# Normalised multi-query attention with rotary positions plus a top-8 expert layer

A Trainium2 kernel in raw Bass, and a series of changes to it. Each change is traced through the code, then its result is given.

The attention part is a list of named steps: `PROLOGUE`, then one window of eight slots per batch (`FIRST_PLAN`, `PLAN` in a loop, `LAST_PLAN`), then `EPILOGUE`. Each compute engine walks the same list in the same order and does its own share of each step. PE fills three PSUM banks, `ring`, in turn; `ring_full` counts the fills, ScalarE or VectorE reads a bank out and raises `ring_taken`, and PE waits for that count before it uses the bank again. Slot `u` prepares pairs ahead (`S`, `m`, `qT`, `qmT`), finishes pairs behind (`pv`, `turn`, `div`), prepares the next batch through `PREPARE` and finishes the previous one through `FINISH`. Other buffers are guarded by their own counting semaphores, and the normalised input and the attention result are spilled to DRAM for the expert part that follows.

## The inputs

The reference program's inputs, by name, type and shape:

~~~text
L0_attn_x: float32 [4, 512, 256]
L0_attn_w_attn: float32 [256, 288]
L0_attn_w_out: float32 [256, 256]
L0_ffn_gate_kernel: float32 [256, 32]
L0_ffn_gate_proj: float32 [32, 256, 96]
L0_ffn_up_proj: float32 [32, 256, 96]
L0_ffn_down_proj: float32 [32, 96, 256]
~~~

## The kernel

This version passes the check below. Parts that the changes do not touch are left out, as marked.

~~~python
from contextlib import ExitStack
import numpy as np
import concourse.bass as bass
from concourse import mybir
F32 = mybir.dt.float32
F32R = mybir.dt.float32r
BF16 = mybir.dt.bfloat16
FP16 = mybir.dt.float16
ALU = mybir.AluOpType
ACT = mybir.ActivationFunctionType
AX = mybir.AxisListType
P = 128
NB, T, D = 4, 512, 256
BLK = T // P
DC = D // P
H, HD = 16, 16
HALF = HD // 2
NQK = (H + 1) * HD
NQKV = (H + 2) * HD
E, M, TOPK = 32, 96, 8
NPROJ = NQKV + E
HID = E * M
NCH = HID // P
GE = 4
GH = GE * M
GC = GH // P
NG = E // GE
HS = 64
KS = 3 * HD
KM = KS + 2
PAIRS = H // 2
VW = 32
SCALE = HD ** -0.5
EPS = 1e-5
RINGS = 3
RING_OFF = ("norm", "xn", "rope", "split", "route", "exp", "pv", "m", "div", "next")
def prologue_steps():
    steps = ["norm", "xn", "xT0", "xT1", "proj0", "proj1", "proj2", "proj3", "rope0", "rope1", "rope2", "split0",
             "kT", "qT0", "qT1"]
    steps += [f"S0.{s}" for s in range(2 * BLK)] + ["m0", "split1", "qT2", "route0"]
    steps += [f"S1.{s}" for s in range(2 * BLK)]
    steps.insert(steps.index("S1.5"), "qmT0")
    for n in (1, 2, 3):
        steps.insert(steps.index(f"S1.{2 * n}"), f"route{n}")
    return [(0, name) for name in steps + ["wT", "next"]]
PREPARE = {(0, 1): ["norm"], (0, 5): ["xn"], (1, 3): ["xT0", "xT1"], (1, 6): ["proj0", "proj1"], (2, 3): ["proj2", "proj3"],
           (2, 5): ["rope0"], (2, 7): ["rope1"], (3, 2): ["rope2"], (3, 1): ["route0"], (3, 4): ["route1"],
           (3, 6): ["route2"], (4, 1): ["route3"], (4, 2): ["split0"], (5, 3): ["wT"], (5, 7): ["kT"],
           (6, 6): ["split1"]}
FINISH = {(1, 6): ["oT0"], (1, 7): ["oT1"], (2, 6): ["out0"], (3, 6): ["out1"]}
def window_plan(first=False, last=False):
    def pair(u):
        return u // PAIRS, u % PAIRS
    slots = []
    for u in range(PAIRS):
        (ds, ps), (dq, pq), (dm, pm), (dp, pp), (dt, pt) = (pair(u + n) for n in (2, 3, 1, -1, -2))
        at = {0: [(0, "exp0"), (0, "exp1")], 1: [(dp, f"pv{pp}.0")], 2: [(dt, f"turn{pt}")],
              3: [(0, "exp2"), (0, "exp3"), (dt, f"div{pt}")], 4: [(dm, f"qmT{pm}")], 5: [(dp, f"pv{pp}.1")], 7: [(dq, f"qT{pq}")]}
        steps = []
        for n in range(2 * BLK):
            before = at.get(n, []) if n in (0, 3) else []
            if n == 0:
                before = [(dm, f"m{pm}")] + before
            steps += before + [(ds, f"S{ps}.{n}")] + ([] if before else at.get(n, []))
            steps += [(1, name) for name in PREPARE.get((u, n), [])]
            steps += [(-1, name) for name in FINISH.get((u, n), [])]
        if u == PAIRS - 1:
            steps.append((1, "next"))
        slots.append([(ahead, name) for ahead, name in steps
                      if not (first and ahead < 0) and not (last and ahead > 0)])
    return slots
def on_ring(name):
    return not name.startswith(RING_OFF)
def ring_order(steps, banks=None):
    order, uses = {}, [0] * RINGS
    for place, step in enumerate(st for st in steps if on_ring(st[1])):
        bank = banks[step][0] if banks else place % RINGS
        order[step] = bank, uses[bank], place
        uses[bank] += 1
    return order, uses
PROLOGUE = prologue_steps()
EPILOGUE = [(-1, name) for name in "turn6 div6 pv7.0 pv7.1 turn7 div7 oT0 oT1 out0 out1".split()]
FIRST_PLAN, PLAN, LAST_PLAN = window_plan(first=True), window_plan(), window_plan(last=True)
ORDER0, USES0 = ring_order(PROLOGUE)
ORDER, USES = ring_order(sum(PLAN, []))
FIRST_ORDER, FIRST_USES = ring_order(sum(FIRST_PLAN, []), ORDER)
LAST_ORDER, LAST_USES = ring_order(sum(LAST_PLAN, []))
END_ORDER, END_USES = ring_order(EPILOGUE)
USED0 = [USES0[i] + FIRST_USES[i] - USES[i] for i in range(RINGS)]
ALL_USES = [USED0[i] + USES[i] * (NB - 1) + LAST_USES[i] + END_USES[i] for i in range(RINGS)]
def program(nc, x, w_attn, w_out, gate_kernel, gate_proj, up_proj, down_proj, cos, sin, ident, sel, out):
    down_rows = down_proj.rearrange("e m d -> (e m) d")
    xT_dram = nc.dram_tensor("xT_spill", (NB, P, 2 * DC * T), F32, kind="Internal").ap()
    acc_dram = nc.dram_tensor("acc_spill", (NB, P, BLK * D), F32, kind="Internal").ap()
    with ExitStack() as ctx:
        def sb(name, shape, dt=F32, where=ctx):
            return where.enter_context(nc.sbuf_tensor(name, shape, dt))
        def psum(name, shape):
            return ctx.enter_context(nc.psum_tensor(name, shape, F32))
        def sems(names):
            return [ctx.enter_context(nc.semaphore(name)) for name in names.split()]
# ... lines 102 to 112 left out
        xs = sb("xs", [P, BLK, D], where=ph1)
        xn = sb("xn", [P, BLK, D], where=ph1)
        bn = sb("bn", [P, BLK, 6], where=ph1)
        mv = sb("mv", [P, BLK, 2], where=ph1)
        veps = sb("veps", [P, BLK], where=ph1)
        rstd = sb("rstd", [P, BLK], where=ph1)
        mhalf = sb("mhalf", [P, BLK], where=ph1)
        xT = sb("xT", [P, 2, DC, T], F32R, ph1)
        qkv = sb("qkv", [P, BLK, NPROJ], where=ph1)
        rot_c = sb("rot_c", [P, BLK, NQK], where=ph1)
        rot_s = sb("rot_s", [P, BLK, NQK], where=ph1)
        qa = sb("qa", [P, BLK, H, HS], where=ph1)
        ka = sb("ka", [P, BLK, 2, HS], where=ph1)
        kT_new = sb("kT_new", [P, T], F32R, ph1)
        kT_cur = sb("kT_cur", [P, T], F32R, ph1)
        v_new = sb("v_new", [P, BLK, VW], where=ph1)
        v_cur = sb("v_cur", [P, BLK, VW], where=ph1)
        qT = sb("qT", [P, 2, T], F32R, ph1)
        qmT = sb("qmT", [P, 2, T], F32R, ph1)
        nmax = sb("nmax", [P, 2, BLK, 2], where=ph1)
        lmax = sb("lmax", [P, BLK], where=ph1)
        ex = sb("ex", [P, BLK, E], where=ph1)
        top8 = sb("top8", [P, BLK, TOPK], where=ph1)
        rest = sb("rest", [P, BLK, E], where=ph1)
        nsum = sb("nsum", [P, BLK], where=ph1)
        nrec = sb("nrec", [P, BLK], where=ph1)
# ... lines 139 to 154 left out
        dT = sb("dT", [P, DC, T])
        acc2 = sb("acc2", [P, BLK, D])
        ring = [psum(f"ring{i}", [P, T]) for i in range(RINGS)]
        sT = [psum(f"sT{i}", [P, 2, T]) for i in range(2)]
        pv = psum("pv", [P, T])
        gate_ps, up_ps, down_ps, wgt_ps, turn_ps = ring, (sT[0][:, 0, :], sT[0][:, 1, :]), sT[1], pv, ring[2]
        consts_in, w_in, wa_hi_done, wo_hi_done, wa_split, wo_split, fixed, identb_done = sems(
            "consts_in w_in wa_hi_done wo_hi_done wa_split wo_split fixed identb_done")
        (waited_apart,) = sems("waited_apart")
        x_in, bn_done, mv_done, veps_done, rstd_done, xn_done, xThi_done, xT_out = sems(
            "x_in bn_done mv_done veps_done rstd_done xn_done xThi_done xT_out")
        ring_full, ring_taken = (sems(" ".join(f"ring_{what}{i}" for i in range(RINGS))) for what in ("full", "taken"))
        rotc_done, rots_done, rot_done, qhi_done, qa_done, khi_done, ka_done, v_done, kT_cur_done, v_cur_done = sems(
            "rotc_done rots_done rot_done qhi_done qa_done khi_done ka_done v_done kT_cur_done v_cur_done")
        lmax_done, lsub_done, ex_done, top8_done, rest_done, nsum_done, nrec_done, selneg_done, wgt_done = sems(
            "lmax_done lsub_done ex_done top8_done rest_done nsum_done nrec_done selneg_done wgt_done")
        w3a_done, w3r_done, w3b_done, w3_done, mhi_done, m_done = sems(
            "w3a_done w3r_done w3b_done w3_done mhi_done m_done")
        (ov_done,) = sems("ov_done")
        sT_full, exp_done, pv_full, pvs_done, orec_done, norm_done, oThi_done = sems(
            "sT_full exp_done pv_full pvs_done orec_done norm_done oThi_done")
        acc_in, acc_out = sems("acc_in acc_out")
        stage_in = sems("stage_in0 stage_in1 stage_in2")
        hi_done, lo_done = sems("hi_done lo_done")
        xT2_in, acc2_in, gate_full, up_full, wps_full, silu_done, gu_done, hid_done, hhi_done, hlo_done = sems(
            "xT2_in acc2_in gate_full up_full wps_full silu_done gu_done hid_done hhi_done hlo_done")
        down_used, dT_done, turn_full, turn_taken, out_done = sems(
            "down_used dT_done turn_full turn_taken out_done")
        PRO = (ORDER0, lambda bank: 0, 0)
        def middle(b, back):
            return ORDER, lambda bank: USES[bank] * b + (USED0[bank] - USES[bank] * back), back
        def win_at(b):
            if isinstance(b, int):
                if b == 0:
                    return (FIRST_ORDER, lambda bank: USES0[bank], 0), PRO
                if b == NB - 1:
                    return (LAST_ORDER, lambda bank: USED0[bank] + USES[bank] * b, 0), middle(b, 1)
                if b == NB:
                    return ((END_ORDER, lambda bank: ALL_USES[bank] - END_USES[bank], 0),)
            return middle(b, 0), middle(b, 1)
        def ring_use(win, ahead, name):
            for order_, before, back in win:
                if (ahead + back, name) in order_:
                    bank, n, _ = order_[ahead + back, name]
                    return bank, before(bank) + n
            raise KeyError(name)
        def ring_wait(eng, which, win, ahead, names, but=None):
            latest = {}
            for name in sorted(names.split(), key=lambda name: next(
                    o[ahead + back, name][2] for o, _, back in win if (ahead + back, name) in o)):
                bank, n = ring_use(win, ahead, name)
                latest[bank] = n
            for bank, n in latest.items():
                if bank != but:
                    eng.wait_ge(which[bank], n + 1)
        def windows(eng, step):
            def window(b, plan):
                for u, steps in enumerate(plan):
                    for ahead, name in steps:
                        step(win_at(b), b, u, b + ahead, ahead, name)
            for ahead, name in PROLOGUE:
                step((PRO,), 0, None, 0, ahead, name)
            window(0, FIRST_PLAN)
            with eng.Fori(1, NB - 1) as b:
                window(b, PLAN)
            window(NB - 1, LAST_PLAN)
            for ahead, name in EPILOGUE:
                step(win_at(NB), NB, None, NB + ahead, ahead, name)
        def wait_apart(eng, semaphore, value):
            eng.wait_ge(semaphore, value)
            eng.sem_inc(waited_apart, 1)
# ... lines 226 to 229 left out
        W_HILO = {"g": (g_hi, g_lo), "u": (u_hi, u_lo), "d": (d_hi, d_lo)}
        def group_at(n):
            kind, g = groups[n]
            raw = stage[:, n % 3, :].rearrange("p (r d) -> p r d", r=GC if kind == "d" else DC)
            if kind == "d":
                return [raw] + [w[:, g * GC:(g + 1) * GC, :] for w in W_HILO[kind]]
            return [raw] + [w[:, :, g * GH:(g + 1) * GH] for w in W_HILO[kind]]
        def rotated(half):
            heads = slice(half * H // 2, (half + 1) * H // 2)
            return rot_c[:].rearrange("p b (h d) -> p b h d", d=HD)[:, :, heads, :], qa[:, :, heads, :]
        block = ctx.enter_context(nc.Block())
        @block.sync
        def _(sp):
            def tok(a, b):
                return a[bass.ds(b, 1), :, :].rearrange("o (b p) d -> p (o b) d", p=P)
            def row(a, b):
                return a[bass.ds(b, 1), :, :].rearrange("o p n -> p (o n)")
            def load_x(j):
                sp.wait_ge(xn_done, BLK * j)
                sp.dma_start(xs[:], tok(x, j)).then_inc(x_in, 16)
# ... lines 250 to 265 left out
            def load_residual(i):
                sp.wait_ge(acc_out, 16 * i)
                sp.dma_start(acc[:], tok(x, i)).then_inc(acc_in, 16)
            def spill_xT(win, j, ahead):
                ring_wait(sp, ring_taken, win, ahead, "xT0 xT1")
                sp.dma_start(row(xT_dram, j), xT[:].rearrange("p a c t -> p (a c t)").bitcast(F32)).then_inc(xT_out, 16)
            def spill_acc(i):
                ring_wait(sp, ring_taken, win_at(i + 1), -1, "out0 out1")
                sp.dma_start(row(acc_dram, i), acc[:].rearrange("p b d -> p (b d)")).then_inc(acc_out, 16)
            sp.dma_start(xs[:], tok(x, 0)).then_inc(x_in, 16)
# ... lines 276 to 305 left out
            def load_batch(b):
                sp.wait_ge(up_full, NCH * b)
                sp.dma_start(xT2[:].rearrange("p a c t -> p (a c t)").bitcast(F32), row(xT_dram, b)).then_inc(xT2_in, 16)
            def load_acc(b):
                sp.wait_ge(out_done, 32 * b)
                sp.dma_start(acc2[:].rearrange("p b d -> p (b d)"), row(acc_dram, b)).then_inc(acc2_in, 16)
            def store(b):
                for half in range(2):
                    sp.wait_ge(turn_taken, 2 * b + half + 1)
                    sp.dma_start(tok(out, b)[:, 2 * half:2 * half + 2, :],
                                 acc2[:, 2 * half:2 * half + 2, :]).then_inc(out_done, 16)
# ... lines 317 to 330 left out
        def _(pool):
# ... lines 332 to 340 left out
            k_both = rc[:, :, H, :].unsqueeze(2).to_broadcast([P, BLK, 2, HD])
            def table(which, lo, hi):
                return cs[:, which, :, lo:hi].unsqueeze(2).to_broadcast([P, BLK, H + 1, hi - lo])
            def step(win, b, u, j, ahead, name):
                if name == "norm":
                    wait_apart(pool, mv_done, BLK * j + BLK)
                    nc.gpsimd.tensor_scalar(veps[:], mv[:, :, 1], EPS, None, ALU.add).then_inc(veps_done, 1)
                    pool.wait_ge(veps_done, j + 1)
                    pool.wait_ge(xn_done, BLK * j)
# ... lines 350 to 352 left out
                elif name == "rope0":
                    ring_wait(pool, ring_taken, win, ahead, "proj0 proj1 proj2 proj3")
                    pool.wait_ge(qhi_done, 4 * j)
                    pool.wait_ge(qa_done, 2 * j)
                    nc.gpsimd.tensor_tensor(rc, xv, table(0, 0, HD), ALU.mult).then_inc(rotc_done, 1)
                elif name == "rope1":
                    nc.gpsimd.tensor_tensor(rs[:, :, :, 0:HALF], xv[:, :, :, HALF:HD], table(1, 0, HALF),
                                            ALU.mult).then_inc(rots_done, 1)
                    nc.gpsimd.tensor_tensor(rs[:, :, :, HALF:HD], xv[:, :, :, 0:HALF], table(1, HALF, HD),
                                            ALU.mult).then_inc(rots_done, 1)
                elif name == "rope2":
                    pool.wait_ge(rotc_done, j + 1)
                    pool.wait_ge(rots_done, 2 * j + 2)
                    nc.gpsimd.tensor_tensor(rot_c[:], rot_c[:], rot_s[:], ALU.add).then_inc(rot_done, 1)
                elif name == "split0" or name == "split1":
                    half = int(name[5:])
                    if half == 0:
                        wait_apart(pool, rot_done, j + 1)
                        nc.gpsimd.tensor_copy(ka[:, :, :, 0:HD].bitcast(F32R), k_both).then_inc(khi_done, 1)
                        nc.gpsimd.tensor_copy(ka[:, :, :, 2 * HD:3 * HD].bitcast(F32R), k_both).then_inc(khi_done, 1)
                        pool.wait_ge(khi_done, 2 * j + 2)
                        nc.gpsimd.tensor_tensor(ka[:, :, :, HD:2 * HD].bitcast(F32R), k_both, ka[:, :, :, 0:HD],
                                                ALU.subtract).then_inc(ka_done, 1)
                    q, parts = rotated(half)
                    pool.wait_ge(qhi_done, 4 * j + 2 * half + 2)
                    nc.gpsimd.tensor_tensor(parts[:, :, :, 2 * HD:3 * HD].bitcast(F32R), q, parts[:, :, :, 0:HD],
                                            ALU.subtract).then_inc(qa_done, 1)
                    if half and u is None:
                        split_wo()
                elif name.startswith("m"):
# ... lines 383 to 388 left out
                    for bank, k in latest.items():
                        pool.wait_ge(ring_taken[bank], k + 1)
                    pool.sem_inc(waited_apart, 1)
                    nc.gpsimd.tensor_copy(m_hi.bitcast(F32R), nmax[:, p % 2, :, :]).then_inc(mhi_done, 1)
# ... lines 393 to 413 left out
            def split_group(n):
                raw, hi, lo = group_at(n)
                pool.wait_ge(hi_done, n + 1)
                nc.gpsimd.tensor_tensor(lo, raw, hi.bitcast(F32), ALU.subtract).then_inc(lo_done, 1)
            def split_wa():
                pool.wait_ge(wa_hi_done, 1)
                nc.gpsimd.tensor_tensor(wa_lo[:], w_raw[:, :, 0:NPROJ], wa_hi[:].bitcast(F32), ALU.subtract).then_inc(wa_split, 1)
            def split_wo():
                pool.wait_ge(wo_hi_done, 1)
                nc.gpsimd.tensor_tensor(wo_lo[:], w_raw[:, :, NPROJ:NPROJ + D], wo_hi[:].bitcast(F32), ALU.subtract).then_inc(wo_split, 1)
            windows(pool, step)
            def hidden_lo(b, c):
                pool.wait_ge(hhi_done, NCH * b + c + 1)
                pool.wait_ge(down_used, NCH * b + max(c - 1, 0))
                nc.gpsimd.tensor_tensor(h_lo[:, c % 2, :], hid[:, c % 2, :], h_hi[:, c % 2, :].bitcast(F32),
                                        ALU.subtract).then_inc(hlo_done, 1)
# ... lines 430 to 441 left out
        def _(act):
            def take(win, ahead, name, dst, src=None):
                bank, n = ring_use(win, ahead, name)
                act.wait_ge(ring_full[bank], n + 1)
                nc.scalar.activation(dst, ring[bank][:] if src is None else src(ring[bank]), ACT.Copy
                                     ).then_inc(ring_taken[bank], 1)
            def step(win, b, u, j, ahead, name):
                if name.startswith("xT"):
# ... lines 450 to 452 left out
                    act.wait_ge(xT_out, 16 * j)
                    nc.scalar.activation(xT[:, 0, c, :], ring[bank][:], ACT.Copy).then_inc(xThi_done, 1)
                elif name.startswith("proj"):
                    k = int(name[4:])
                    if k == 0:
                        act.wait_ge(rot_done, j)
                        act.wait_ge(lsub_done, j)
                        act.wait_ge(v_done, j)
                    take(win, ahead, name, qkv[:, k, :], lambda bank: bank[:, 0:NPROJ])
                elif name == "rope0":
                    ring_wait(act, ring_taken, win, ahead, "proj0 proj1 proj2 proj3")
                    act.wait_ge(v_cur_done, j)
                    act.wait_ge(fixed, 6)
                    nc.scalar.activation(v_new[:, :, 0:HD], qkv[:, :, NQK:NQKV], ACT.Copy).then_inc(v_done, 1)
                elif name.startswith("split"):
                    half = int(name[5:])
                    q, parts = rotated(half)
                    act.wait_ge(rot_done, j + 1)
                    if ahead:
                        ring_wait(act, ring_full, win, 0, f"qmT{(half + 1) * PAIRS // 2 - 1}")
                    for k in range(2):
                        nc.scalar.activation(parts[:, :, :, k * HD:(k + 1) * HD].bitcast(F32R), q, ACT.Copy
                                             ).then_inc(qhi_done, 1)
                elif name == "route0":
                    act.wait_ge(lsub_done, j + 1)
                    nc.scalar.activation(ex[:], ex[:], ACT.Exp).then_inc(ex_done, 1)
                elif name == "kT":
                    act.wait_ge(kT_cur_done, j)
                    take(win, ahead, name, kT_new[:])
                elif name == "wT":
                    take(win, ahead, name, wT3[:, bass.ds(j * T, T)], lambda bank: bank[0:3 * E, 0:T // 2].bitcast(BF16))
                elif name.startswith("qT"):
                    take(win, ahead, name, qT[:, int(name[2:]) % 2, :])
                elif name.startswith("qmT"):
                    take(win, ahead, name, qmT[:, int(name[3:]) % 2, :])
                elif name.startswith("exp"):
                    exp(b, u, int(name[3:]))
                    if isinstance(b, int) and b == 0 and name == "exp3":
                        split_group(u)
                elif name.startswith("pv") and name.endswith(".1"):
                    p = int(name[2:-2])
                    act.wait_ge(pv_full, PAIRS * j + p + 1)
                    nc.scalar.activation(pvs[:, p % 2, :], pv[:], ACT.Copy).then_inc(pvs_done, 1)
                    if p == PAIRS - 1 and not (isinstance(b, int) and b == NB):
                        take_v(b)
                elif name == "next" and u is None:
                    take_v(0)
                elif name.startswith("oT"):
                    ring_wait(act, ring_full, win, ahead, name)
                    nc.scalar.activation(oT[:, 0, int(name[2:]), :], ring[ring_use(win, ahead, name)[0]][:], ACT.Copy
                                         ).then_inc(oThi_done, 1)
            def exp(b, u, kb):
                n = BLK * u + kb
                act.wait_ge(sT_full, BLK * PAIRS * b + n + 1)
                if kb == 0:
                    act.wait_ge(pv_full, max(u - 1, 0) if isinstance(b, int) and b == 0 else
                                PAIRS * b + u - 1)
                nc.scalar.activation(probs[:, u % 2, kb, :, :], sT[n % 2][:], ACT.Exp, scale=SCALE).then_inc(exp_done, 1)
            def take_v(b):
                if isinstance(b, int) and b == 0:
                    act.wait_ge(v_done, 1)
                nc.scalar.activation(v_cur[:], v_new[:], ACT.Copy).then_inc(v_cur_done, 1)
            def split_group(n):
                raw, hi, lo = group_at(n)
                act.wait_ge(stage_in[n % 3], 32 * (n // 3 + 1))
                nc.scalar.activation(hi, raw, ACT.Copy).then_inc(hi_done, 1)
# ... lines 519 to 524 left out
            def silu(b, c):
                act.wait_ge(gate_full, NCH * b + c + 1)
                act.wait_ge(gu_done, NCH * b + max(c - 1, 0))
                nc.scalar.activation(act_g[:, c % 2, :], gate_ps[c % 2][:], ACT.Silu).then_inc(silu_done, 1)
            def hidden_hi(b, c):
                act.wait_ge(hid_done, NCH * b + c + 1)
                act.wait_ge(down_used, NCH * b + max(c - 1, 0))
                nc.scalar.activation(h_hi[:, c % 2, :], hid[:, c % 2, :], ACT.Copy).then_inc(hhi_done, 1)
            def experts(b, split=False):
                for c in range(NCH + 1):
                    if c < NCH:
                        silu(b, c)
                    if c:
                        hidden_hi(b, c - 1)
                        if split and (c - 1) % GC < 2 and (c - 1) // GC + 1 < NG:
                            split_group(order["ud"[(c - 1) % GC], (c - 1) // GC + 1])
                act.wait_ge(down_used, NCH * b + NCH)
                act.wait_ge(turn_full, 2 * b)
                nc.scalar.activation(dT[:, 0, :], down_ps[:, 0, :], ACT.Copy).then_inc(dT_done, 1)
# ... lines 544 to 548 left out
            with act.Fori(1, NB) as b:
                experts(b)
        @block.vector
        def _(dve):
            def step(win, b, u, j, ahead, name):
                if name == "norm":
                    dve.wait_ge(x_in, 16 * j + 16)
                    for k in range(BLK):
                        nc.vector.bn_stats(bn[:, k, :], xs[:, k, :]).then_inc(bn_done, 1)
                    dve.wait_ge(xn_done, BLK * j)
                    wait_apart(dve, bn_done, BLK * j + BLK)
                    for k in range(BLK):
                        nc.vector.bn_aggr(mv[:, k, :], bn[:, k, :]).then_inc(mv_done, 1)
                elif name == "xn":
                    dve.wait_ge(rstd_done, j + 1)
                    for k in range(BLK):
                        nc.vector.tensor_scalar(xn[:, k, :], xs[:, k, :], mv[:, k, 0:1], rstd[:, k:k + 1],
                                                ALU.subtract, ALU.mult).then_inc(xn_done, 1)
                elif name.startswith("xT"):
                    c = int(name[2:])
                    bank, n = ring_use(win, ahead, name)
                    dve.wait_ge(xThi_done, DC * j + c + 1)
                    nc.vector.tensor_tensor(xT[:, 1, c, :], ring[bank][:], xT[:, 0, c, :].bitcast(F32),
                                            ALU.subtract).then_inc(ring_taken[bank], 1)
                elif name == "route0":
                    logits = qkv[:, :, NQKV:NPROJ]
                    ring_wait(dve, ring_taken, win, ahead, "proj0 proj1 proj2 proj3")
                    dve.wait_ge(w3_done, j)
                    nc.vector.tensor_reduce(lmax[:], logits, AX.X, ALU.max).then_inc(lmax_done, 1)
                    dve.wait_ge(lmax_done, j + 1)
                    nc.vector.tensor_tensor(ex[:], logits, lmax[:].unsqueeze(2).to_broadcast([P, BLK, E]),
                                            ALU.subtract).then_inc(lsub_done, 1)
                elif name == "route1":
                    wait_apart(dve, ex_done, j + 1)
                    for k in range(BLK):
                        nc.vector.max(top8[:, k, :], ex[:, k, :]).then_inc(top8_done, 1)
                elif name == "route2":
                    wait_apart(dve, top8_done, BLK * j + BLK)
                    for k in range(BLK):
                        nc.vector.match_replace(out=rest[:, k, :], in_to_replace=top8[:, k, :], in_values=ex[:, k, :],
                                                imm_value=-1.0).then_inc(rest_done, 1)
                    nc.vector.tensor_reduce(nsum[:], top8[:], AX.X, ALU.add, negate=True).then_inc(nsum_done, 1)
                elif name == "route3":
                    dve.wait_ge(nsum_done, j + 1)
                    nc.vector.reciprocal(nrec[:], nsum[:]).then_inc(nrec_done, 1)
                    dve.wait_ge(rest_done, BLK * j + BLK)
                    nc.vector.scalar_tensor_tensor(out=wgt[:], in0=rest[:], scalar=0.0, in1=ex[:], op0=ALU.max,
# ... lines 596 to 600 left out
                elif name.startswith("S"):
# ... lines 602 to 606 left out
                    nc.vector.tensor_reduce(nmax[:, p % 2, s // 2, s % 2:s % 2 + 1], ring[bank][:], AX.X, ALU.max,
                                            negate=True).then_inc(ring_taken[bank], 1)
                elif name.startswith("turn"):
                    p = int(name[4:])
                    bank, n = ring_use(win, ahead, name)
                    if not (isinstance(j, int) and PAIRS * j + p < 2):
                        dve.wait_ge(norm_done, PAIRS * j + p - 1)
                    dve.wait_ge(ring_full[bank], n + 1)
                    sums = ring[bank][:].rearrange("p (b k h v) -> p b h v k", b=BLK, k=2, h=2)
                    for h in range(2):
                        last = nc.vector.tensor_reduce(ov[:, p % 2, :, h, :], sums[:, :, h, 0:HD + 1, :], AX.X, ALU.add)
                        if h == 0:
                            last.then_inc(ov_done, 1)
                    last.then_inc(ring_taken[bank], 1)
                elif name.startswith("div"):
                    p = int(name[3:])
                    dve.wait_ge(ov_done, PAIRS * j + p + 1)
                    ring_wait(dve, ring_taken, win, ahead, f"turn{p}")
                    nc.vector.reciprocal(orec[:, p % 2, :, :], ov[:, p % 2, :, :, HD]).then_inc(orec_done, 1)
                elif name.startswith("oT"):
                    k, bank = int(name[2:]), ring_use(win, ahead, name)[0]
                    dve.wait_ge(oThi_done, DC * j + k + 1)
                    nc.vector.tensor_tensor(oT[:, 1, k, :], ring[bank][:], oT[:, 0, k, :].bitcast(F32),
                                            ALU.subtract).then_inc(ring_taken[bank], 1)
                elif name.startswith("out"):
                    k, bank = int(name[3:]), ring_use(win, ahead, name)[0]
                    if k == 0:
                        dve.wait_ge(acc_in, 16 * j + 16)
                    ring_wait(dve, ring_full, win, ahead, name)
                    at = slice(2 * k, 2 * k + 2)
                    nc.vector.tensor_tensor(acc[:, at, :], ring[bank][:].rearrange("p (b d) -> p b d", b=2), acc[:, at, :],
                                            ALU.add).then_inc(ring_taken[bank], 1)
                elif name == "next":
                    if u is None:
                        ring_wait(dve, ring_taken, win, ahead, "kT")
                    else:
                        dve.wait_ge(sT_full, BLK * PAIRS * j)
                    nc.vector.tensor_copy(kT_cur[:], kT_new[:].bitcast(F32)).then_inc(kT_cur_done, 1)
            windows(dve, step)
            def experts(b):
                for c in range(NCH):
                    k = NCH * b + c
                    dve.wait_ge(silu_done, k + 1)
                    dve.wait_ge(up_full, k + 1)
                    dve.wait_ge(hlo_done, NCH * b + max(c - 1, 0))
                    nc.vector.tensor_tensor(hid[:, c % 2, :], up_ps[c % 2], act_g[:, c % 2, :],
                                            ALU.mult).then_inc(gu_done, 1)
                    dve.wait_ge(gu_done, k + 1)
                    dve.wait_ge(wps_full, k + 1)
                    nc.vector.tensor_tensor(hid[:, c % 2, :], hid[:, c % 2, :], wgt_ps[:], ALU.mult).then_inc(hid_done, 1)
                dve.wait_ge(down_used, NCH * b + NCH)
                dve.wait_ge(turn_full, 2 * b)
                nc.vector.tensor_copy(dT[:, 1, :], down_ps[:, 1, :]).then_inc(dT_done, 1)
                dve.wait_ge(acc2_in, 16 * b + 16)
                for half in range(2):
# ... lines 662 to 669 left out
        def _(pe):
            def three(dst, stat_hi, stat_lo, mov_hi, mov_lo, first, last):
                pe.matmul(dst, stat_hi, mov_hi, start=first, stop=False)
                pe.matmul(dst, stat_hi, mov_lo, start=False, stop=False)
                return pe.matmul(dst, stat_lo, mov_hi, start=False, stop=last)
            def step(win, b, u, j, ahead, name):
# ... lines 676 to 683 left out
                if not (isinstance(n, int) and n == 0):
                    pe.wait_ge(ring_taken[use], n)
                if name.startswith("xT"):
                    c = int(name[2:])
# ... lines 688 to 692 left out
                elif name.startswith("proj"):
                    k = int(name[4:])
                    if k == 0:
                        ring_wait(pe, ring_taken, win, ahead, "xT0 xT1", but=use)
                    if isinstance(j, int) and j == 0:
                        pe.wait_ge(wa_split, 1)
# ... lines 699 to 702 left out
                elif name == "kT":
                    pe.wait_ge(ka_done, j + 1)
                    for k in range(BLK):
                        mm = pe.transpose(bank[:, k * P:(k + 1) * P], ka[:, k, :, :].rearrange("p t s -> p (t s)"), identf[:])
# ... lines 707 to 711 left out
                elif name.startswith("q"):
# ... lines 713 to 716 left out
                    elif p % (PAIRS // 2) == 0:
                        pe.wait_ge(qa_done, 2 * j + 2 * p // PAIRS + 1)
                    for k in range(BLK):
                        mm = pe.transpose(bank[:, k * P:(k + 1) * P],
# ... lines 721 to 732 left out
                elif name.startswith("out"):
                    half = int(name[3:])
                    if half == 0:
                        pe.wait_ge(wo_split, 1)
                        ring_wait(pe, ring_taken, win, ahead, "oT0 oT1", but=use)
                    for k in range(2):
                        at = slice((2 * half + k) * P, (2 * half + k + 1) * P)
                        for c in range(DC):
                            mm = three(bank[:, k * D:(k + 1) * D], oT[:, 0, c, at], oT[:, 1, c, at],
                                       wo_hi[:, c, :], wo_lo[:, c, :], c == 0, c == DC - 1)
                else:
                    p, s = map(int, name[1:].split("."))
                    qb, lo = s // 2, HS * (s % 2)
                    if s == 0:
                        ring_wait(pe, ring_taken, win, ahead, "kT qT0" if p == 0 else f"qT{p}", but=use)
                    mm = pe.matmul(bank[:], qT[lo:lo + KS, p % 2, qb * P:(qb + 1) * P], kT_new[lo:lo + KS, :],
                                   start=True, stop=True, tile_position=(lo, 0))
                mm.then_inc(ring_full[use], 1)
            def scores(win, b, u, kb):
                n = BLK * u + kb
                if kb == 0:
                    ring_wait(pe, ring_taken, win, 0, f"qmT{u}")
                    if u == 0:
                        pe.wait_ge(kT_cur_done, b + 1)
                if not (isinstance(b, int) and BLK * PAIRS * b + n < 2):
                    pe.wait_ge(exp_done, BLK * PAIRS * b + n - 1)
                for h in range(2):
                    lo = HS * h
                    mm = pe.matmul(sT[n % 2][:, h, :], kT_cur[lo:lo + KM, kb * P:(kb + 1) * P], qmT[lo:lo + KM, u % 2, :],
                                   start=True, stop=True, tile_position=(lo, 0))
                mm.then_inc(sT_full, 1)
            def probs_v(b, p, half):
                kbs = (2 * half, 2 * half + 1)
                if half == 0:
# ... lines 767 to 769 left out
                    if p == 0:
                        pe.wait_ge(v_cur_done, b + 1)
                for kb in kbs:
                    for h in range(2):
# ... lines 774 to 779 left out
            def project(b, c, w_hi, w_lo, dst):
                at = slice(c * P, (c + 1) * P)
                for dc in range(DC):
                    mm = three(dst, w_hi[:, dc, at], w_lo[:, dc, at], xT2[:, 0, dc, :], xT2[:, 1, dc, :],
                               dc == 0, dc == DC - 1)
                return mm
            def down(b, c):
                if c == 0:
                    pe.wait_ge(dT_done, 2 * b)
                pe.wait_ge(hlo_done, NCH * b + c + 1)
                pe.wait_ge(lo_done, order["d", c // GC] + 1)
                for dc in range(DC):
                    at = slice(dc * P, (dc + 1) * P)
                    mm = three(down_ps[:, dc, :], d_hi[:, c, at], d_lo[:, c, at], h_hi[:, c % 2, :], h_lo[:, c % 2, :],
                               c == 0, c == NCH - 1)
                mm.then_inc(down_used, 1)
            for bank in range(RINGS):
                pe.wait_ge(ring_taken[bank], ALL_USES[bank])
            def experts(b):
                pe.wait_ge(xT2_in, 16 * b + 16)
# ... lines 800 to 822 left out
_INS = ["L0_attn_x", "L0_attn_w_attn", "L0_attn_w_out", "L0_ffn_gate_kernel", "L0_ffn_gate_proj", "L0_ffn_up_proj",
        "L0_ffn_down_proj"]
def _constants():
    pos = np.float32(10000.0) ** ((np.float32(-2.0) * np.arange(0, HD, 2, dtype=np.float32) - np.float32(1.0)) / np.float32(HD))
    angles = np.arange(T, dtype=np.float32)[:, None] * pos[None, :].astype(np.float32)
    c, s = np.cos(angles).astype(np.float32), np.sin(angles).astype(np.float32)
    def tokens_on_partitions(a):
        return np.ascontiguousarray(a.reshape(BLK, P, HD).transpose(1, 0, 2))
    return {
        "cos": tokens_on_partitions(np.concatenate([c, c], 1)),
        "sin": tokens_on_partitions(np.concatenate([-s, s], 1)),
        "ident": np.eye(P, dtype=np.float32),
        "sel": np.tile(np.repeat(np.eye(E, dtype=np.float16), M, axis=1), (3, 1)),
    }
def kernel(**inputs):
# ... lines 838 to 844 left out
    for name, a in {**given, **_constants()}.items():
        arrays[f"in_{name}_dram"] = a
        args.append(nc.dram_tensor(f"in_{name}_dram", a.shape, _mybir.dt.from_np(a.dtype), kind="ExternalInput").ap())
    out = nc.dram_tensor("out_0_dram", (NB, T, D), _mybir.dt.float32, kind="ExternalOutput").ap()
# ... lines 849 to 852 left out
~~~

## The check

Each version is built for the chip and then run in the instruction-level simulator with its race detector on. The run must end, and the outputs must be finite and agree with the reference within bounds. A version can fail by a data race (a PSUM bank conflict among them), a semaphore race, a deadlock, NaN or inf, wrong values, a read of memory that it has not written, or a refusal by the build. The simulator fills memory that was never written with NaN and refuses most reads of bytes that still belong to an earlier tile.

## Change 1, to the kernel above

~~~diff
--- before.py
+++ after.py
@@ -33,21 +33,22 @@
 SCALE = HD ** -0.5
 EPS = 1e-5
 RINGS = 3
-RING_OFF = ("norm", "xn", "rope", "split", "route", "exp", "pv", "m", "div", "next")
+RING_OFF = ("norm", "xn", "rope", "split", "route", "exp", "pv", "m", "div", "lo",
+            "kS", "next")
 def prologue_steps():
-    steps = ["norm", "xn", "xT0", "xT1", "proj0", "proj1", "proj2", "proj3", "rope0", "rope1", "rope2", "split0",
-             "kT", "qT0", "qT1"]
+    steps = ["norm", "xn", "xT0", "lo.xT0", "xT1", "lo.xT1", "proj0", "proj1", "proj2", "proj3", "rope0", "rope1", "rope2", "split0",
+             "kT", "kS", "qT0", "qT1"]
     steps += [f"S0.{s}" for s in range(2 * BLK)] + ["m0", "split1", "qT2", "route0"]
     steps += [f"S1.{s}" for s in range(2 * BLK)]
     steps.insert(steps.index("S1.5"), "qmT0")
     for n in (1, 2, 3):
         steps.insert(steps.index(f"S1.{2 * n}"), f"route{n}")
     return [(0, name) for name in steps + ["wT", "next"]]
-PREPARE = {(0, 1): ["norm"], (0, 5): ["xn"], (1, 3): ["xT0", "xT1"], (1, 6): ["proj0", "proj1"], (2, 3): ["proj2", "proj3"],
-           (2, 5): ["rope0"], (2, 7): ["rope1"], (3, 2): ["rope2"], (3, 1): ["route0"], (3, 4): ["route1"],
-           (3, 6): ["route2"], (4, 1): ["route3"], (4, 2): ["split0"], (5, 3): ["wT"], (5, 7): ["kT"],
-           (6, 6): ["split1"]}
-FINISH = {(1, 6): ["oT0"], (1, 7): ["oT1"], (2, 6): ["out0"], (3, 6): ["out1"]}
+PREPARE = {(0, 1): ["norm"], (0, 5): ["xn"], (0, 7): ["xT0"], (1, 0): ["lo.xT0"], (1, 3): ["xT1"], (1, 4): ["lo.xT1"],
+           (2, 2): ["proj0"], (2, 5): ["proj1"], (2, 7): ["proj2"], (3, 1): ["proj3"], (3, 2): ["rope0"],
+           (3, 5): ["rope1"], (4, 1): ["rope2"], (4, 3): ["route0"], (4, 5): ["route1", "split0"], (4, 7): ["route2"],
+           (5, 1): ["kT"], (5, 2): ["route3"], (5, 7): ["kS"], (6, 3): ["wT"], (6, 6): ["split1"]}
+FINISH = {(1, 6): ["oT0"], (1, 7): ["lo.oT0"], (2, 3): ["oT1"], (2, 4): ["lo.oT1"], (3, 3): ["out0"], (3, 6): ["out1"]}
 def window_plan(first=False, last=False):
     def pair(u):
         return u // PAIRS, u % PAIRS
@@ -564,9 +565,8 @@
                     for k in range(BLK):
                         nc.vector.tensor_scalar(xn[:, k, :], xs[:, k, :], mv[:, k, 0:1], rstd[:, k:k + 1],
                                                 ALU.subtract, ALU.mult).then_inc(xn_done, 1)
-                elif name.startswith("xT"):
-                    c = int(name[2:])
-                    bank, n = ring_use(win, ahead, name)
+                elif name.startswith("lo.xT"):
+                    c, bank = int(name[5:]), ring_use(win, ahead, name[3:])[0]
                     dve.wait_ge(xThi_done, DC * j + c + 1)
                     nc.vector.tensor_tensor(xT[:, 1, c, :], ring[bank][:], xT[:, 0, c, :].bitcast(F32),
                                             ALU.subtract).then_inc(ring_taken[bank], 1)
@@ -623,8 +623,8 @@
                     dve.wait_ge(ov_done, PAIRS * j + p + 1)
                     ring_wait(dve, ring_taken, win, ahead, f"turn{p}")
                     nc.vector.reciprocal(orec[:, p % 2, :, :], ov[:, p % 2, :, :, HD]).then_inc(orec_done, 1)
-                elif name.startswith("oT"):
-                    k, bank = int(name[2:]), ring_use(win, ahead, name)[0]
+                elif name.startswith("lo.oT"):
+                    k, bank = int(name[5:]), ring_use(win, ahead, name[3:])[0]
                     dve.wait_ge(oThi_done, DC * j + k + 1)
                     nc.vector.tensor_tensor(oT[:, 1, k, :], ring[bank][:], oT[:, 0, k, :].bitcast(F32),
                                             ALU.subtract).then_inc(ring_taken[bank], 1)
~~~

The change moves the VectorE low-part subtractions into separate `lo.xT` and `lo.oT` steps, adds a `kS` step name and reschedules `PREPARE` and `FINISH`. Two things are to be checked: whether every `oT` step, those of `EPILOGUE` included, has a step that writes its low part and raises `ring_taken`, and whether `kT_new` is rewritten at `kT` only after the last `S7` matmul has read it.

`EPILOGUE` still ends in `oT0 oT1 out0 out1`, while VectorE's only branch for that subtraction is now `name.startswith("lo.oT")`. In the epilogue no step writes `oT[:, 1, k, :]` or raises `ring_taken` for the two `oT` uses, and PE's `out0` waits for both. This fault lies behind all four windows.

`S7` runs in slot 5, since `pair(u + 2)` gives pair 7 there, and its eight matmuls read `kT_new[lo:lo + KS, :]`. `PREPARE` places `kT` at (5, 1), behind `S7.1` and `pv4.0`. ScalarE writes `kT_new[:]` through `take`, which waits for `ring_full` of the `kT` transposes. The Trainium skill (TensorE: Matmul & The Clock Gate) states that matmuls complete in program order, so this wait covers `S7.0` and `S7.1`. `act.wait_ge(kT_cur_done, j)` covers only the copy into `kT_cur`.

`S7.2` to `S7.7` stand behind `kT` on PE, and ScalarE waits for none of them. In window 0 the next batch's keys go into `kT_new` unordered against the read of `S7.2`, a data race met long before the epilogue.

Verdict: it fails with a data race.

Result: the version failed with a data race.

~~~text
RaceCondition: Single-core race (core 0)
WRITE(kT_new) without proper synchronization with prior op READ(kT_new) which is PE instruction #283, but this WRITE is only synchronized with PE instructions through #282.
Prior Instruction I-3773 :  PE Matmult wait:S[ring_taken2]>=31 out=[dt.float32@ring2_set:[[512, 128], [1, 512]]] in=[dt.float32r@kT_new_set:[[512, 48], [1, 512]], dt.float32r@qT_set+640:[[1024, 48], [1, 128]]] start_tensor_calc=True stop_tensor_calc=True tile_size=(64, 128) tile_position=(0, 0)  update:S[ring_full2]++1
Current Instruction I-1086 : ACT Activation wait:S[ring_full1]>=29 out=[dt.float32r@kT_new_set:[[512, 128], [1, 512]]] in=[dt.float32@ring1_set:[[512, 128], [1, 512]], 0, 1, 0] func=ActivationFunctionType.Copy  update:S[ring_taken1]++1
~~~

## Change 2, to the kernel above

This one passes the check and is taken as given; a later change starts from it.

~~~diff
--- before.py
+++ after.py
@@ -123,7 +123,7 @@
         rot_s = sb("rot_s", [P, BLK, NQK], where=ph1)
         qa = sb("qa", [P, BLK, H, HS], where=ph1)
         ka = sb("ka", [P, BLK, 2, HS], where=ph1)
-        kT_new = sb("kT_new", [P, T], F32R, ph1)
+        kT_next, kT_new = (sb(n, [P, T], F32R, ph1) for n in ("kT_next", "kT_new"))
         kT_cur = sb("kT_cur", [P, T], F32R, ph1)
         v_new = sb("v_new", [P, BLK, VW], where=ph1)
         v_cur = sb("v_cur", [P, BLK, VW], where=ph1)
@@ -164,8 +164,8 @@
         x_in, bn_done, mv_done, veps_done, rstd_done, xn_done, xThi_done, xT_out = sems(
             "x_in bn_done mv_done veps_done rstd_done xn_done xThi_done xT_out")
         ring_full, ring_taken = (sems(" ".join(f"ring_{what}{i}" for i in range(RINGS))) for what in ("full", "taken"))
-        rotc_done, rots_done, rot_done, qhi_done, qa_done, khi_done, ka_done, v_done, kT_cur_done, v_cur_done = sems(
-            "rotc_done rots_done rot_done qhi_done qa_done khi_done ka_done v_done kT_cur_done v_cur_done")
+        rotc_done, rots_done, rot_done, qhi_done, qa_done, khi_done, ka_done, v_done, kT_new_done, kT_cur_done, v_cur_done = sems(
+            "rotc_done rots_done rot_done qhi_done qa_done khi_done ka_done v_done kT_new_done kT_cur_done v_cur_done")
         lmax_done, lsub_done, ex_done, top8_done, rest_done, nsum_done, nrec_done, selneg_done, wgt_done = sems(
             "lmax_done lsub_done ex_done top8_done rest_done nsum_done nrec_done selneg_done wgt_done")
         w3a_done, w3r_done, w3b_done, w3_done, mhi_done, m_done = sems(
~~~

## Change 3, on top of change 2

~~~diff
--- before.py
+++ after.py
@@ -33,21 +33,22 @@
 SCALE = HD ** -0.5
 EPS = 1e-5
 RINGS = 3
-RING_OFF = ("norm", "xn", "rope", "split", "route", "exp", "pv", "m", "div", "next")
+RING_OFF = ("norm", "xn", "rope", "split", "route", "exp", "pv", "m", "div", "lo",
+            "kS", "next")
 def prologue_steps():
-    steps = ["norm", "xn", "xT0", "xT1", "proj0", "proj1", "proj2", "proj3", "rope0", "rope1", "rope2", "split0",
-             "kT", "qT0", "qT1"]
+    steps = ["norm", "xn", "xT0", "lo.xT0", "xT1", "lo.xT1", "proj0", "proj1", "proj2", "proj3", "rope0", "rope1", "rope2", "split0",
+             "kT", "kS", "qT0", "qT1"]
     steps += [f"S0.{s}" for s in range(2 * BLK)] + ["m0", "split1", "qT2", "route0"]
     steps += [f"S1.{s}" for s in range(2 * BLK)]
     steps.insert(steps.index("S1.5"), "qmT0")
     for n in (1, 2, 3):
         steps.insert(steps.index(f"S1.{2 * n}"), f"route{n}")
     return [(0, name) for name in steps + ["wT", "next"]]
-PREPARE = {(0, 1): ["norm"], (0, 5): ["xn"], (1, 3): ["xT0", "xT1"], (1, 6): ["proj0", "proj1"], (2, 3): ["proj2", "proj3"],
-           (2, 5): ["rope0"], (2, 7): ["rope1"], (3, 2): ["rope2"], (3, 1): ["route0"], (3, 4): ["route1"],
-           (3, 6): ["route2"], (4, 1): ["route3"], (4, 2): ["split0"], (5, 3): ["wT"], (5, 7): ["kT"],
-           (6, 6): ["split1"]}
-FINISH = {(1, 6): ["oT0"], (1, 7): ["oT1"], (2, 6): ["out0"], (3, 6): ["out1"]}
+PREPARE = {(0, 1): ["norm"], (0, 5): ["xn"], (0, 7): ["xT0"], (1, 1): ["lo.xT0"], (1, 3): ["xT1"], (1, 4): ["lo.xT1"],
+           (2, 2): ["proj0"], (2, 5): ["proj1"], (2, 7): ["proj2"], (3, 1): ["proj3"], (3, 2): ["rope0"],
+           (3, 5): ["rope1"], (4, 1): ["rope2"], (4, 3): ["route0"], (4, 5): ["route1", "split0"], (4, 7): ["route2"],
+           (5, 1): ["kT"], (5, 2): ["route3"], (5, 7): ["kS"], (6, 3): ["wT"], (6, 6): ["split1"]}
+FINISH = {(1, 6): ["oT0"], (1, 7): ["lo.oT0"], (2, 3): ["oT1"], (2, 4): ["lo.oT1"], (3, 3): ["out0"], (3, 6): ["out1"]}
 def window_plan(first=False, last=False):
     def pair(u):
         return u // PAIRS, u % PAIRS
@@ -55,7 +56,7 @@
     for u in range(PAIRS):
         (ds, ps), (dq, pq), (dm, pm), (dp, pp), (dt, pt) = (pair(u + n) for n in (2, 3, 1, -1, -2))
         at = {0: [(0, "exp0"), (0, "exp1")], 1: [(dp, f"pv{pp}.0")], 2: [(dt, f"turn{pt}")],
-              3: [(0, "exp2"), (0, "exp3"), (dt, f"div{pt}")], 4: [(dm, f"qmT{pm}")], 5: [(dp, f"pv{pp}.1")], 7: [(dq, f"qT{pq}")]}
+              3: [(0, "exp2"), (0, "exp3"), (dt, f"div{pt}")], 4: [(dm, f"qmT{pm}")], 5: [(dp, f"pv{pp}.1")], 6: [(dq, f"qT{pq}")]}
         steps = []
         for n in range(2 * BLK):
             before = at.get(n, []) if n in (0, 3) else []
@@ -79,7 +80,7 @@
         uses[bank] += 1
     return order, uses
 PROLOGUE = prologue_steps()
-EPILOGUE = [(-1, name) for name in "turn6 div6 pv7.0 pv7.1 turn7 div7 oT0 oT1 out0 out1".split()]
+EPILOGUE = [(-1, name) for name in "turn6 div6 pv7.0 pv7.1 turn7 div7 oT0 lo.oT0 oT1 lo.oT1 out0 out1".split()]
 FIRST_PLAN, PLAN, LAST_PLAN = window_plan(first=True), window_plan(), window_plan(last=True)
 ORDER0, USES0 = ring_order(PROLOGUE)
 ORDER, USES = ring_order(sum(PLAN, []))
@@ -477,8 +478,8 @@
                     act.wait_ge(lsub_done, j + 1)
                     nc.scalar.activation(ex[:], ex[:], ACT.Exp).then_inc(ex_done, 1)
                 elif name == "kT":
-                    act.wait_ge(kT_cur_done, j)
-                    take(win, ahead, name, kT_new[:])
+                    act.wait_ge(kT_new_done, j)
+                    take(win, ahead, name, kT_next[:])
                 elif name == "wT":
                     take(win, ahead, name, wT3[:, bass.ds(j * T, T)], lambda bank: bank[0:3 * E, 0:T // 2].bitcast(BF16))
                 elif name.startswith("qT"):
@@ -564,9 +565,8 @@
                     for k in range(BLK):
                         nc.vector.tensor_scalar(xn[:, k, :], xs[:, k, :], mv[:, k, 0:1], rstd[:, k:k + 1],
                                                 ALU.subtract, ALU.mult).then_inc(xn_done, 1)
-                elif name.startswith("xT"):
-                    c = int(name[2:])
-                    bank, n = ring_use(win, ahead, name)
+                elif name.startswith("lo.xT"):
+                    c, bank = int(name[5:]), ring_use(win, ahead, name[3:])[0]
                     dve.wait_ge(xThi_done, DC * j + c + 1)
                     nc.vector.tensor_tensor(xT[:, 1, c, :], ring[bank][:], xT[:, 0, c, :].bitcast(F32),
                                             ALU.subtract).then_inc(ring_taken[bank], 1)
@@ -623,8 +623,8 @@
                     dve.wait_ge(ov_done, PAIRS * j + p + 1)
                     ring_wait(dve, ring_taken, win, ahead, f"turn{p}")
                     nc.vector.reciprocal(orec[:, p % 2, :, :], ov[:, p % 2, :, :, HD]).then_inc(orec_done, 1)
-                elif name.startswith("oT"):
-                    k, bank = int(name[2:]), ring_use(win, ahead, name)[0]
+                elif name.startswith("lo.oT"):
+                    k, bank = int(name[5:]), ring_use(win, ahead, name[3:])[0]
                     dve.wait_ge(oThi_done, DC * j + k + 1)
                     nc.vector.tensor_tensor(oT[:, 1, k, :], ring[bank][:], oT[:, 0, k, :].bitcast(F32),
                                             ALU.subtract).then_inc(ring_taken[bank], 1)
@@ -636,10 +636,12 @@
                     at = slice(2 * k, 2 * k + 2)
                     nc.vector.tensor_tensor(acc[:, at, :], ring[bank][:].rearrange("p (b d) -> p b d", b=2), acc[:, at, :],
                                             ALU.add).then_inc(ring_taken[bank], 1)
+                elif name == "kS":
+                    ring_wait(dve, ring_taken, win, ahead, "kT")
+                    nc.vector.tensor_copy(kT_new[:], kT_next[:].bitcast(F32)).then_inc(kT_new_done, 1)
                 elif name == "next":
-                    if u is None:
-                        ring_wait(dve, ring_taken, win, ahead, "kT")
-                    else:
+                    dve.wait_ge(kT_new_done, j + 1)
+                    if u is not None:
                         dve.wait_ge(sT_full, BLK * PAIRS * j)
                     nc.vector.tensor_copy(kT_cur[:], kT_new[:].bitcast(F32)).then_inc(kT_cur_done, 1)
             windows(dve, step)
@@ -744,7 +746,9 @@
                     p, s = map(int, name[1:].split("."))
                     qb, lo = s // 2, HS * (s % 2)
                     if s == 0:
-                        ring_wait(pe, ring_taken, win, ahead, "kT qT0" if p == 0 else f"qT{p}", but=use)
+                        ring_wait(pe, ring_taken, win, ahead, f"qT{p}", but=use)
+                        if p == 0:
+                            pe.wait_ge(kT_new_done, j + 1)
                     mm = pe.matmul(bank[:], qT[lo:lo + KS, p % 2, qb * P:(qb + 1) * P], kT_new[lo:lo + KS, :],
                                    start=True, stop=True, tile_position=(lo, 0))
                 mm.then_inc(ring_full[use], 1)
~~~

The change stages keys through `kT_next` with a `kS` copy into `kT_new`, moves the low-part subtractions into `lo.` steps, and reschedules the window. Two things are to be checked: whether `kS` overwrites `kT_new` only after the old batch's `S7` matmuls and `next` copy have read it, and whether each `lo.` step raises `ring_taken` before VectorE needs a later use of that bank.

`kS` stands at (5, 7), behind `S7.7`, the old batch's last reader of `kT_new` on PE. VectorE's queue is in order, and just ahead of `kS` it holds the `S7.7` reduction of the bank that matmul filled, a read the version it starts from already orders behind the matmul. Matmuls complete in program order, so all `S7` reads are over. The old `next` copy, one window earlier or in the prologue, raises `kT_cur_done`, which PE waits for in `scores` in slot 0, ahead of the `S7` matmuls, and VectorE waits for `ring_full` of `S7.7` ahead of `kS`. `kT_new_done` rises once per batch: `kT` waits for `j` before refilling `kT_next`, while `S0.0` and `next` wait for `j + 1`. `kS` itself waits for `ring_taken` of `kT`.

In `PLAN`, `xT0` has ring place 11 and its bank returns at place 14, `S3.2`; `lo.xT0` follows `S3.1`. `xT1` has 17 and 20, with `lo.xT1` ahead of `S3.5`. `oT0` has 23 and 26, with `lo.oT0` ahead of slot 2. `oT1` has 31 and 34, with `lo.oT1` ahead of `S4.5`. Each release precedes VectorE's own step on the bank's next use, and each waits only for ScalarE's earlier step. `EPILOGUE` lists each `lo.oT` directly behind its `oT`.

Verdict: it passes the check.

Result: the version passed the check.

## Change 4, on top of change 3

~~~diff
--- before.py
+++ after.py
@@ -44,7 +44,7 @@
     for n in (1, 2, 3):
         steps.insert(steps.index(f"S1.{2 * n}"), f"route{n}")
     return [(0, name) for name in steps + ["wT", "next"]]
-PREPARE = {(0, 1): ["norm"], (0, 5): ["xn"], (0, 7): ["xT0"], (1, 1): ["lo.xT0"], (1, 3): ["xT1"], (1, 4): ["lo.xT1"],
+PREPARE = {(0, 1): ["norm"], (0, 5): ["xn"], (0, 7): ["xT0"], (1, 0): ["lo.xT0"], (1, 3): ["xT1"], (1, 4): ["lo.xT1"],
            (2, 2): ["proj0"], (2, 5): ["proj1"], (2, 7): ["proj2"], (3, 1): ["proj3"], (3, 2): ["rope0"],
            (3, 5): ["rope1"], (4, 1): ["rope2"], (4, 3): ["route0"], (4, 5): ["route1", "split0"], (4, 7): ["route2"],
            (5, 1): ["kT"], (5, 2): ["route3"], (5, 7): ["kS"], (6, 3): ["wT"], (6, 6): ["split1"]}
@@ -55,14 +55,11 @@
     slots = []
     for u in range(PAIRS):
         (ds, ps), (dq, pq), (dm, pm), (dp, pp), (dt, pt) = (pair(u + n) for n in (2, 3, 1, -1, -2))
-        at = {0: [(0, "exp0"), (0, "exp1")], 1: [(dp, f"pv{pp}.0")], 2: [(dt, f"turn{pt}")],
-              3: [(0, "exp2"), (0, "exp3"), (dt, f"div{pt}")], 4: [(dm, f"qmT{pm}")], 5: [(dp, f"pv{pp}.1")], 6: [(dq, f"qT{pq}")]}
-        steps = []
+        at = {0: [(dq, f"qT{pq}"), (0, "exp1")], 1: [(dp, f"pv{pp}.0")], 2: [(dt, f"turn{pt}"), (0, "exp2")],
+              3: [(dm, f"qmT{pm}"), (0, "exp3"), (dt, f"div{pt}")], 5: [(dp, f"pv{pp}.1")]}
+        steps = [(dm, f"m{pm}"), (0, "exp0")]
         for n in range(2 * BLK):
-            before = at.get(n, []) if n in (0, 3) else []
-            if n == 0:
-                before = [(dm, f"m{pm}")] + before
-            steps += before + [(ds, f"S{ps}.{n}")] + ([] if before else at.get(n, []))
+            steps += [(ds, f"S{ps}.{n}")] + at.get(n, [])
             steps += [(1, name) for name in PREPARE.get((u, n), [])]
             steps += [(-1, name) for name in FINISH.get((u, n), [])]
         if u == PAIRS - 1:
~~~

The change reorders each slot, with `m` and `exp0` first, `qT` after the first `S` step and `qmT` after the fourth, and moves `lo.xT0` to (1, 0). Two things are to be checked: whether `lo.xT0` releases the bank of `xT0` before VectorE waits on a step behind its next use, and whether each half of `qT` is rewritten only after its `S` matmuls have read it.

A slot's ring steps now run `S.0`, `qT`, `S.1`, `S.2`, `turn`, `S.3`, `qmT`, then `S.4` to `S.7`. `xT0` has place 11, bank 2; `S3.0` has 12, `qT4` 13, and `S3.1` takes bank 2 again at 14. At (1, 0) `lo.xT0` stands behind `S3.0` and directly ahead of `S3.1` on VectorE. `S3.0` uses bank 0, which VectorE released at `S2.6`, so VectorE reaches `lo.xT0`, and `xThi_done` comes from ScalarE's earlier `xT0`. The others hold too: `xT1` 19 returns at 22 with `lo.xT1` behind 20, `oT0` 23 at 26 with `lo.oT0` behind 24, `oT1` 33 at 36 with `lo.oT1` behind 34.

In slot `u`, `qT{u+3}` overwrites half `(u + 1) % 2`, last read by `S{u+1}` in slot `u - 1`. `take` waits for `ring_full` of the transposes, which PE queued behind those matmuls and which complete in that order. `S{u+2}`, running in this slot, reads the other half. `S{u+3}.0` waits for `ring_taken` of its `qT`. Both halves are safe.

Verdict: it passes the check.

Result: the version passed the check.

## Change 5, on top of change 3

~~~diff
--- before.py
+++ after.py
@@ -565,8 +565,9 @@
                     for k in range(BLK):
                         nc.vector.tensor_scalar(xn[:, k, :], xs[:, k, :], mv[:, k, 0:1], rstd[:, k:k + 1],
                                                 ALU.subtract, ALU.mult).then_inc(xn_done, 1)
-                elif name.startswith("lo.xT"):
-                    c, bank = int(name[5:]), ring_use(win, ahead, name[3:])[0]
+                elif name.startswith("xT"):
+                    c = int(name[2:])
+                    bank, n = ring_use(win, ahead, name)
                     dve.wait_ge(xThi_done, DC * j + c + 1)
                     nc.vector.tensor_tensor(xT[:, 1, c, :], ring[bank][:], xT[:, 0, c, :].bitcast(F32),
                                             ALU.subtract).then_inc(ring_taken[bank], 1)
~~~

The change makes VectorE run the `xT` low-part subtraction at the `xT` steps instead of the `lo.xT` steps, which stay in the plans. Two things are to be checked: whether each `xT` use still gets its low part and exactly one `ring_taken` increment, and whether VectorE's earlier wait on `xThi_done` can be met without any later VectorE step.

VectorE now matches `name.startswith("xT")`, and `lo.xT0` and `lo.xT1` match none of its branches. Both stay off the ring through `"lo"` in `RING_OFF`, so places and banks do not move. `ring_use(win, ahead, name)` with `xT0` gives the bank that `name[3:]` gave. Each batch still has two subtractions into `xT[:, 1, c, :]`, with `c` 0 and 1, and one `ring_taken` each, which `spill_xT` and PE's `proj0` count.

At `xT0`, (0, 7), VectorE waits for `xThi_done` at `2 * j + 1`. ScalarE raises it in its own `xT0` step. PE fills place 11, bank 2, whose previous use `S2.6` at place 8 VectorE has already released, and VectorE's `xn` is at (0, 5). ScalarE's `act.wait_ge(xT_out, 16 * j)` asks for the spills of earlier batches, whose `ring_taken` counts rose a window before or in the prologue. `xT1`, place 17, follows `S3.2` at 14 in bank 2, also released. No link of either wait needs a later VectorE step, and the spill's read of `xT` is over before either half is rewritten.

Verdict: it passes the check.

Result: the version passed the check.

## Change 6, on top of change 3

~~~diff
--- before.py
+++ after.py
@@ -56,7 +56,7 @@
     for u in range(PAIRS):
         (ds, ps), (dq, pq), (dm, pm), (dp, pp), (dt, pt) = (pair(u + n) for n in (2, 3, 1, -1, -2))
         at = {0: [(0, "exp0"), (0, "exp1")], 1: [(dp, f"pv{pp}.0")], 2: [(dt, f"turn{pt}")],
-              3: [(0, "exp2"), (0, "exp3"), (dt, f"div{pt}")], 4: [(dm, f"qmT{pm}")], 5: [(dp, f"pv{pp}.1")], 6: [(dq, f"qT{pq}")]}
+              3: [(0, "exp2"), (0, "exp3"), (dt, f"div{pt}")], 4: [(dm, f"qmT{pm}")], 5: [(dp, f"pv{pp}.1")], 7: [(dq, f"qT{pq}")]}
         steps = []
         for n in range(2 * BLK):
             before = at.get(n, []) if n in (0, 3) else []
~~~

The change moves the `qT` step of each slot from after the seventh `S` step to after the eighth. Two things are to be checked: whether `lo.xT0` and `lo.oT0` still release their banks before VectorE waits on a step behind the next use of those banks, and whether each `qT` half is complete before the next slot's `S` matmuls read it.

Leaving out `PREPARE` and `FINISH`, a slot's last ring steps are now `S.6`, `S.7`, `qT`. `xT0` follows `qT3` in slot 0 and keeps place 11, bank 2; `S3.0` has 12, `S3.1` 13, and bank 2 returns at 14 with `S3.2`. `lo.xT0` at (1, 1) stands behind `S3.1`, ahead of `S3.2`. `oT0` at (1, 6) has place 22, bank 1; `S3.7` has 23, `qT4` 24, and bank 1 returns at 25 with `S4.0`. `lo.oT0` at (1, 7) is VectorE's step between `S3.7` and `S4.0`. `S3.7` uses bank 2, released by VectorE at `S3.5`, and `oThi_done` comes from ScalarE's `oT0`, which stands ahead of its `qT4`. Both releases happen before the bank is awaited.

`qT{u+3}` follows `S.7` in slot `u` and is read from `S{u+3}.0`, the next slot's first ring step. There PE runs `ring_wait(pe, ring_taken, win, ahead, f"qT{p}", but=use)`; for `qT3`, bank 1, and `S3.0`, bank 0, the wait is issued. `ring_taken` rises when ScalarE's copy into `qT` completes, so the half is whole. The half it overwrites belonged to `S{u+1}`, already finished on PE.

Verdict: it passes the check.

Result: the version passed the check.
